# A change to a kernel

A Trainium2 kernel in raw Bass. Each change is traced through the code before it is run; then its result is given, and at the end why.

## The inputs

From the reference program:

~~~python
kernel_name = 'mk_decoder_postln_d2_seqx_r4_151b4e'
~~~

The reference program's inputs, by name, type and shape:

~~~text
x: float32 [16, 128, 512]
ctx_2048: float32 [16, 128, 512]
L0_attn_wq_down: float32 [512, 192]
L0_attn_q_norm_w: float32 [192]
L0_attn_wq_up: float32 [192, 2048]
L0_attn_wq_rope: float32 [192, 1024]
L0_attn_wkv_down: float32 [512, 128]
L0_attn_kv_norm_w: float32 [128]
L0_attn_wkv_up: float32 [128, 4096]
L0_attn_wk_rope: float32 [512, 64]
L0_attn_wo: float32 [2048, 512]
L0_xattn_W_q: float32 [128, 512]
L0_xattn_W_kv: float32 [128, 1024]
L0_xattn_W_out: float32 [512, 128]
L0_xattn_b_out: float32 [128]
L0_ffn_in_gamma: float32 [512]
L0_ffn_in_beta: float32 [512]
L0_ffn_agg_w: float32 [512, 512]
L0_ffn_agg_b: float32 [512]
L0_ffn_pn_gamma: float32 [512]
L0_ffn_pn_beta: float32 [512]
L0_ffn_d1_w: float32 [512, 2048]
L0_ffn_d1_b: float32 [2048]
L0_ffn_d2_w: float32 [2048, 512]
L0_ffn_d2_b: float32 [512]
L0_ffn_bc_w: float32 [512, 512]
L0_ffn_bc_b: float32 [512]
L0_ffn_gate_w: float32 [512, 512]
L0_ffn_gate_b: float32 [512]
L0_ffn_out_gamma: float32 [512]
L0_ffn_out_beta: float32 [512]
L1_attn_Wq: float32 [512, 512]
L1_attn_bq: float32 [512]
L1_attn_Wk: float32 [512, 512]
L1_attn_bk: float32 [512]
L1_attn_Wv: float32 [512, 512]
L1_attn_bv: float32 [512]
L1_attn_Wo: float32 [512, 512]
L1_attn_bo: float32 [512]
L1_xattn_w: float32 [512]
L1_xattn_u: float32 [512]
L1_ffn_w1: float32 [2048, 512]
L1_ffn_w2: float32 [512, 2048]
~~~

## The kernel

This version passes the check below. Parts that the changes do not touch are left out, as marked.

~~~python
from contextlib import ExitStack
import concourse.bass as bass
from concourse import mybir
F32 = mybir.dt.float32
F32R = mybir.dt.float32r
BF16 = mybir.dt.bfloat16
ACT = mybir.ActivationFunctionType
ALU = mybir.AluOpType
X = mybir.AxisListType.X
B, T, D = 16, 128, 512
NC = D // 128
H0, QR, KVR, DN, DR = 16, 192, 128, 128, 64
# ... lines 13 to 16 left out
class Bank:
    def __init__(self, ctx, nc, name, uses, shared=None):
        self.t = shared.t if shared else ctx.enter_context(nc.psum_tensor(name, [128, 512], F32))
        self.filled = ctx.enter_context(nc.semaphore(name + "_filled"))
        self.drained = ctx.enter_context(nc.semaphore(name + "_drained"))
        self.order = {u: n for n, (u, _) in enumerate(uses)}
        self.before = {}
# ... lines 24 to 27 left out
        self.after = {u: self.before[u] + parts for u, parts in uses}
# ... lines 29 to 35 left out
class Steps:
    def __init__(self, ctx, nc, name, steps):
        self.sem = ctx.enter_context(nc.semaphore(name))
# ... lines 39 to 50 left out
def wait_apart(eng, sem, value, tick):
    eng.wait_ge(sem, value)
    eng.sem_inc(tick, 1)
def reciprocal_deviation(pool, moments, at, steps, b, var, rstd, power, eps, tick, one="eps", two="rstd"):
    wait_apart(pool, moments, at, tick)
# ... lines 56 to 58 left out
def layer0_attention(nc, dram):
    with ExitStack() as ctx:
        def sb(name, shape, dt=F32):
            return ctx.enter_context(nc.sbuf_tensor(name, shape, dt))
        def sem(name):
            return ctx.enter_context(nc.semaphore(name))
        ident = sb("ident", [128, 128])
# ... lines 66 to 84 left out
        with ExitStack() as prep:
# ... lines 86 to 88 left out
            wo = prep.enter_context(nc.sbuf_tensor("wo", [128, H0, D], F32))
            fold = [prep.enter_context(nc.psum_tensor(f"fold{i}", [128, 512], F32)) for i in range(8)]
            a_in = prep.enter_context(nc.semaphore("absorb_inputs_loaded"))
            vo_in = prep.enter_context(nc.semaphore("output_inputs_loaded"))
            folded = prep.enter_context(nc.semaphore("fold_filled"))
            kept = prep.enter_context(nc.semaphore("fold_drained"))
# ... lines 95 to 97 left out
            def _(sp):
# ... lines 99 to 102 left out
                sp.dma_start(wo[:], dram["wo0"]).then_inc(vo_in, 16)
# ... lines 104 to 110 left out
            def _(pool):
                pool.memset(ident[:], 0.0).then_inc(made, 1)
# ... lines 113 to 115 left out
                pool.affine_select(out=ident[:], in_=ident[:], compare_op=ALU.not_equal, fill=1.0, base=0,
# ... lines 117 to 120 left out
            def _(pe):
# ... lines 122 to 129 left out
                for h in range(H0):
                    pe.wait_ge(kept, h + 1)
                    pe.matmul(fold[h % 8][:], wvT[:, h, :], wo[:, h, :], start=True, stop=True).then_inc(folded, 1)
# ... lines 133 to 261 left out
        def _(pe):
            def first(b):
                return isinstance(b, int) and b == 0
            def attn(b, s, ended):
                if s == XT:
                    pe.wait_ge(x_in, b * 16 + 16)
                    pe.wait_ge(at.drained, at.empty(b, "x"))
                    for c in range(NC):
                        mm = pe.transpose(at.t[:, c * 128:(c + 1) * 128], xin[:, c * 128:(c + 1) * 128], ident[:])
# ... lines 271 to 278 left out
                if s == CT:
# ... lines 280 to 282 left out
                    for c in range(2):
                        pe.transpose(at.t[0:QC, c * 128:(c + 1) * 128], lat[:, c * QC:(c + 1) * QC], ident[:])
                    pe.transpose(at.t[:, 256:384], kvc[:], ident[:])
                    pe.transpose(at.t[:, 384:512], kr[:], ident[:]).then_inc(at.filled, 1)
# ... lines 287 to 320 left out
                if s in PT:
# ... lines 322 to 326 left out
                    for j in range(4):
                        mm = pe.transpose(at.t[:, j * 128:(j + 1) * 128], pa[:, g % 2, j * 128:(j + 1) * 128], ident[:])
# ... lines 329 to 371 left out
            def turn(b, t):
# ... lines 373 to 375 left out
                for m in range(4):
                    mm = pe.transpose(bank.t[:, m * 128:(m + 1) * 128], px[:, t % 4, m * 128:(m + 1) * 128], ident[:])
# ... lines 378 to 732 left out
            def slots(before, b, ahead):
                for t in range(TX):
                    if t + 1 < TX and b is not None:
                        norm(b, t + 1)
                    if t + 1 == TX and ahead is not None:
                        norm(ahead, 0)
                    if t == YB_SUM and before is not None:
                        finish(before)
                    if ahead is not None:
                        attn(ahead, t)
            slots(None, None, 0)
            slots(None, 0, 1)
            with pool.Fori(1, B - 1) as b:
                slots(b - 1, b, b + 1)
            slots(B - 2, B - 1, None)
            finish(B - 1)
MAGIC = 12582912.0
HID = 2048
# ... lines 751 to 757 stand in the diff
        d1 = sb("d1", [128, NC, HID])
        d2 = sb("d2", [128, NH, D])
        sq_w = sb("square_weight", [128, NC, D])
        small = {n: sb(n, [B, D]) for n in ("ing", "inb", "aggb", "png", "pnb", "d2b", "bcb")}
        d1b = sb("d1b", [B, HID])
        th = sb("th", [B, D])
        tb = sb("tb", [B, D])
        t = sb("t", [B, D])
        tT = sb("tT", [128, NC, B])
        h = sb("h", [B, HID])
        hT = sb("hT", [128, NH, B])
        st = sb("st", [B, 8])
        rs = sb("rs", [B, 1])
        power = sb("powerb", [B, 1])
        ones = sb("ones", [128, 128])
        ws = sb("ws", [128, HID])
        ws2 = sb("ws2", [128, HID])
        dg2 = sb("dg2", [128, 128])
        wb = sb("wb", [128, HID], BF16)
        dg = sb("dg", [128, D])
        wsum = sb("wsum", [128, 4])
# ... lines 779 to 785 stand in the diff
            pool_s = Steps(c, nc, "first_gpsimd", "power ones eps rstd")
            pe_s = Steps(c, nc, "first_tensor", "t agg")
            tp = c.enter_context(nc.psum_tensor("tp", [128, 512], F32))
            ps = c.enter_context(nc.psum_tensor("ps", [128, 512], F32))
            block = c.enter_context(nc.Block())
            @block.sync
            def _(sp):
# ... lines 793 to 804 stand in the diff
                pool.memset(ones[:], 1.0).then_inc(*pool_s.did("ones"))
                pool.wait_ge(dve_s.sem, dve_s.at(0, "moments"))
                pool.tensor_scalar(rs[:], st[:, 7:8], 1e-6, 1.0, ALU.add, ALU.mult).then_inc(*pool_s.did("eps"))
                pool.wait_ge(pool_s.sem, pool_s.at(0, "eps"))
# ... lines 809 to 815 stand in the diff
                dve.wait_ge(pool_s.sem, pool_s.at(0, "rstd"))
                dve.tensor_scalar(t[:], th[:], st[:, 6:7], rs[:, 0:1], ALU.subtract, ALU.mult)\
                    .then_inc(*dve_s.did("normed"))
                dve.wait_ge(dve_s.sem, dve_s.at(0, "normed"))
                dve.tensor_tensor(t[:], t[:], small["ing"][:], ALU.mult).then_inc(*dve_s.did("scaled"))
                dve.wait_ge(dve_s.sem, dve_s.at(0, "scaled"))
                dve.tensor_tensor(t[:], t[:], small["inb"][:], ALU.add).then_inc(*dve_s.did("t"))
                dve.wait_ge(pe_s.sem, pe_s.at(0, "agg"))
                dve.tensor_tensor(th[:], ps[0:B, :], small["aggb"][:], ALU.add).then_inc(*dve_s.did("th"))
            @block.scalar
            def _(act):
                act.wait_ge(pe_s.sem, pe_s.at(0, "t"))
                act.activation(tT[:].rearrange("p c m -> p (c m)"), tp[:, 0:NC * B], ACT.Copy)\
                    .then_inc(*act_s.did("tT"))
            @block.tensor
            def _(pe):
                pe.wait_ge(dve_s.sem, dve_s.at(0, "t"))
                for n in range(NC):
# ... lines 834 to 839 stand in the diff
        with ExitStack() as c:
            act_s = Steps(c, nc, "steps_scalar", "g0 g1 w1b g2 w2b g3")
            dve_s = Steps(c, nc, "steps_vector", "stats moments normed scaled t biased "
                          "sum1 mean1 inv1 a10 a11 a12 a13 shift1 diag1 sum2 mean2 inv2 a2 shift2 diag2")
            pool_s = Steps(c, nc, "steps_gpsimd", "eps rstd")
            pe_tick = c.enter_context(nc.semaphore("tensor_waits"))
            w1_in = c.enter_context(nc.semaphore("w1_rows_loaded"))
            w2_in = c.enter_context(nc.semaphore("w2_rows_loaded"))
            start = c.enter_context(nc.semaphore("staging_free"))
            tt = Bank(c, nc, "tt", [("t", 1)])
            ht = Bank(c, nc, "ht", [(f"h{n}", 1) for n in range(4)])
            hb = [Bank(c, nc, "ha", [("h0", 1), ("h2", 1)]), Bank(c, nc, "hb", [("h1", 1), ("h3", 1)])]
            dy = Bank(c, nc, "dy", [("y", 1)])
            tw = Bank(c, nc, "tw", [(f"a{n}", 1) for n in range(4)] + [(f"b{n}", 1) for n in range(4)])
            ts = Bank(c, nc, "ts", [("a", 1), ("b", 1)])
            banks = [tt, ht, *hb, dy, tw, ts]
            twb = tw.t[:].bitcast(BF16)[:, 0:512]
# ... lines 857 to 862 stand in the diff
                                 dram["w1"][bass.ds(k, 1)].rearrange("o p j n -> (o p) j n")).then_inc(w1_in, 16)
                    sp.dma_start(ws2[:], dram["w2"][bass.ds(k, 1)].rearrange("o p n -> (o p) n")).then_inc(w2_in, 16)
            @block.gpsimd
            def _(pool):
                with pool.Fori(0, K_STEPS) as k:
                    reciprocal_deviation(pool, dve_s.sem, dve_s.at(k, "moments"), pool_s, k, st[:, 7:8], rs[:],
                                         power[:], 1e-6, tick)
            @block.vector
            def _(dve):
# ... lines 872 to 878 stand in the diff
                    cols = slice(n * D, (n + 1) * D)
                    dve.wait_ge(dve_s.sem, dve_s.at(k, "biased"))
                    dve.tensor_tensor(h[:, cols], bank.t[0:B, :], d1b[:, cols], ALU.add).then_inc(bank.drained, 1)
                with dve.Fori(0, K_STEPS) as k:
                    dve.wait_ge(dy.drained, k * 1 + START)
                    dve.bn_stats(st[:, 0:6], th[:]).then_inc(*dve_s.did("stats"))
                    wait_apart(dve, dve_s.sem, dve_s.at(k, "stats"), tick2)
                    dve.bn_aggr(st[:, 6:8], st[:, 0:6]).then_inc(*dve_s.did("moments"))
                    dve.wait_ge(pool_s.sem, pool_s.at(k, "rstd"))
                    dve.tensor_scalar(t[:], th[:], st[:, 6:7], rs[:, 0:1], ALU.subtract, ALU.mult)\
                        .then_inc(*dve_s.did("normed"))
                    dve.wait_ge(dve_s.sem, dve_s.at(k, "normed"))
                    dve.tensor_tensor(t[:], t[:], small["png"][:], ALU.mult).then_inc(*dve_s.did("scaled"))
                    dve.wait_ge(dve_s.sem, dve_s.at(k, "scaled"))
                    dve.tensor_tensor(t[:], t[:], small["pnb"][:], ALU.add).then_inc(*dve_s.did("t"))
                    dve.tensor_tensor(tb[:], th[:], small["d2b"][:], ALU.add).then_inc(*dve_s.did("biased"))
                    dve.wait_ge(w1_in, k * 16 + 16)
                    rows = ws[:].rearrange("p (j n) -> p j n", j=4)
# ... lines 897 to 907 left out
                    dve.tensor_tensor(dg[:].rearrange("p (j n) -> p j n", j=4), spread(ident[:], 4),
# ... lines 909 to 924 left out
                    dve.tensor_scalar(dg2[:], ident[:], wscale[:, 0:1], None, ALU.mult).then_inc(*dve_s.did("diag2"))
                    hidden(k, 2)
                    for j in range(4):
                        dve.wait_ge(tw.filled, tw.full(k, f"a{j}"))
                        dve.tensor_copy(W["w1q"][:, :, bass.ds(k * 512 + j * 128, 128)],
# ... lines 930 to 934 left out
            def _(act):
# ... lines 936 to 943 left out
                with act.Fori(0, K_STEPS) as k:
# ... lines 945 to 955 left out
                    act.activation(W["s1"][:, bass.ds(k * 512, 512)], ts.t[:], ACT.Copy).then_inc(ts.drained, 1)
# ... lines 957 to 960 left out
                    for n in range(4):
                        act.wait_ge(tw.filled, tw.full(k, f"b{n}"))
                        act.activation(W["w2q"][:, 4 * n:4 * n + 4, bass.ds(k * 128, 128)],
                                       twb.rearrange("p (c n) -> p c n", c=4), ACT.Copy).then_inc(tw.drained, 1)
                    act.wait_ge(ts.filled, ts.full(k, "b"))
                    act.activation(W["s2"][:, bass.ds(k * 128, 128)], ts.t[:, 0:128], ACT.Copy).then_inc(ts.drained, 1)
                    turned(k, 3)
                    act.wait_ge(ts.drained, ts.read(k, "b"))
                    act.sem_inc(start, 1)
            @block.tensor
            def _(pe):
                def up(k, n):
                    bank = hb[n % 2]
                    pe.wait_ge(bank.drained, bank.empty(k, f"h{n}"))
                    for c_ in range(NC):
                        mm = pe.matmul(bank.t[0:B, :], tT[:, c_, :], d1[:, c_, n * D:(n + 1) * D],
                                       start=(c_ == 0), stop=(c_ == NC - 1))
                    mm.then_inc(bank.filled, 1)
                def down(k, n):
                    pe.wait_ge(act_s.sem, act_s.at(k, f"g{n}"))
                    wait_apart(pe, ht.drained, ht.empty(k, f"h{n}"), pe_tick)
                    for j in range(4):
                        mm = pe.transpose(ht.t[:, j * B:(j + 1) * B], h[:, (4 * n + j) * 128:(4 * n + j + 1) * 128],
                                          ident[0:B, 0:B])
                    mm.then_inc(ht.filled, 1)
                    pe.wait_ge(ht.drained, ht.read(k, f"h{n}"))
# ... lines 987 to 992 stand in the diff
                        mm.then_inc(dy.filled, 1)
                def ternary(k, which, view):
                    for n in range(4):
                        pe.wait_ge(tw.drained, tw.empty(k, f"{which}{n}"))
# ... lines 997 to 1003 stand in the diff
                    for n in range(NC):
                        mm = pe.transpose(tt.t[:, n * B:(n + 1) * B], t[:, n * 128:(n + 1) * 128], ident[0:B, 0:B])
                    mm.then_inc(tt.filled, 1)
                    pe.wait_ge(tt.drained, tt.read(k, "t"))
                    up(k, 0)
                    up(k, 1)
                    down(k, 0)
                    up(k, 2)
                    down(k, 1)
                    pe.wait_ge(act_s.sem, act_s.at(k, "w1b"))
                    ternary(k, "a", lambda n, j: wb[:, n * D + j * 128:n * D + (j + 1) * 128])
                    pe.wait_ge(dve_s.sem, dve_s.at(k, "diag1"))
                    pe.wait_ge(ts.drained, ts.empty(k, "a"))
                    pe.matmul(ts.t[:], ones[:], dg[:], start=True, stop=True).then_inc(ts.filled, 1)
                    up(k, 3)
                    down(k, 2)
                    pe.wait_ge(act_s.sem, act_s.at(k, "w2b"))
                    ternary(k, "b", lambda n, j: wb[:, (4 * n + j) * 128:(4 * n + j + 1) * 128])
# ... lines 1022 to 1025 left out
        with ExitStack() as c:
            steps = Steps(c, nc, "last_steps", "turned tT bc summed halved")
            bc_in = c.enter_context(nc.semaphore("bc_loaded"))
            out = c.enter_context(nc.semaphore("half_broadcast_stored"))
# ... lines 1030 to 1034 left out
            def _(sp):
                sp.dma_start(sq_w[:], dram["bc"]).then_inc(bc_in, 16)
                sp.wait_ge(steps.sem, steps.at(0, "halved"))
                sp.dma_start(dram["hb"], t[:]).then_inc(out, 16)
                sp.wait_ge(out, 16)
            @block.tensor
            def _(pe):
                for n in range(NC):
                    mm = pe.transpose(tp[:, n * B:(n + 1) * B], th[:, n * 128:(n + 1) * 128], ident[0:B, 0:B])
                mm.then_inc(*order["turned"])
                pe.wait_ge(bc_in, 16)
                pe.wait_ge(steps.sem, steps.at(0, "tT"))
                for n in range(NC):
                    mm = pe.matmul(ps[0:B, :], tT[:, n, :], sq_w[:, n, :], start=(n == 0), stop=(n == NC - 1))
                mm.then_inc(*order["bc"])
            @block.vector
            def _(dve):
                dve.wait_ge(steps.sem, steps.at(0, "turned"))
                dve.tensor_copy(tT[:].rearrange("p c m -> p (c m)"), tp[:, 0:NC * B]).then_inc(*order["tT"])
                dve.wait_ge(steps.sem, steps.at(0, "bc"))
                dve.tensor_tensor(t[:], ps[0:B, :], small["bcb"][:], ALU.add).then_inc(*order["summed"])
# ... lines 1056 to 1069 stand in the diff
        power = sb("power2", [128, 1])
        wreset = sb("wreset", [128, NC, T])
        reset = sb("reset", [128, NC, T])
        x2 = sb("x2t", [128, D])
        hb = sb("hbt", [128, D])
        xT = sb("xTt", [128, NC, 128])
        tg = sb("tg", [128, D])
        r3 = sb("r3", [128, D])
        st = sb("st3", [128, 8])
        rs = sb("rs3", [128, 1])
        st4 = sb("st4", [128, 8])
        rs4 = sb("rs4", [128, 1])
        x3b = sb("x3b", [128, D])
        r4 = sb("r4", [128, D])
        x3T = sb("x3Tt", [128, NC, 128])
        qT = sb("qT1", [128, 4, 128])
        kT = sb("kT1", [128, 4, 128])
        v = sb("v1", [128, D])
# ... lines 1088 to 1106 left out
        r5 = sb("r5", [128, D])
        x5 = sb("x5", [128, D])
        st5 = sb("st5", [128, 8])
        rs5 = sb("rs5", [128, 1])
        sc = sb("sc", [128, 8])
        tq = sb("tq", [128, D])
        hmax = sb("hmax", [128, 4])
        xq = sb("xq", [128, D], BF16)
        xqT = sb("xqT", [128, NC, 128], BF16)
        h = sb("h1", [128, HID])
        hq = sb("hq", [128, HID], BF16)
        hqT = sb("hqT", [128, NH, 128], BF16)
        e = Bank(ctx, nc, "e", [("x2T", 1), ("gate", 1)])
        f = [Bank(ctx, nc, "f0", [("x3T", 1), ("s0", 1), ("p0", 1), ("o", 1), ("y", 1)]),
             Bank(ctx, nc, "f1", [("q", 1), ("s1", 1), ("p1", 1)]),
             Bank(ctx, nc, "f2", [("k", 1), ("s2", 1), ("p2", 1)]),
             Bank(ctx, nc, "f3", [("v", 1), ("s3", 1), ("p3", 1)])]
        kv = Bank(ctx, nc, "kv", [("kT", 1), ("vT", 1)])
# ... lines 1125 to 1130 stand in the diff
        A1 = Steps(ctx, nc, "stage1_scalar", "tanh")
        P1 = Steps(ctx, nc, "stage1_gpsimd", "epsf rstdf og ob eps3 rstd3")
        D2 = Steps(ctx, nc, "stage2_vector", "max0 max1 max2 max3 inv0 inv1 inv2 inv3 stats moments x4")
        A2 = Steps(ctx, nc, "stage2_scalar", "exp0 exp1 exp2 exp3")
        P2 = Steps(ctx, nc, "stage2_gpsimd", "x3b norm0 norm1 norm2 norm3 eps rstd")
        D3 = Steps(ctx, nc, "stage3_vector", "on no a e a2 e2 e2v p q ap num aq den inv y")
        A3 = Steps(ctx, nc, "stage3_scalar", "x4r expo expn")
        P3 = Steps(ctx, nc, "stage3_gpsimd", "uk before wo ev")
        D4 = Steps(ctx, nc, "stage4_vector", "stats moments x5 amax clip inv127 s127 m127 round bound "
                   "hm0 hm1 hm2 hm3 hmax hclip hinv hs127 hm127 hround0 hbound0 hround1 hbound1 scaled stats6 moments6 out")
        A4 = Steps(ctx, nc, "stage4_scalar", "xq g0 g1 g2 g3 hq0 hq1")
        P4 = Steps(ctx, nc, "stage4_gpsimd", "eps rstd eps6 rstd6")
        SLOTS = 9
        def pipeline(eng, stages):
            def iteration(i):
                for s in range(SLOTS):
                    for lead, stage in stages:
                        if not isinstance(i, int) or 0 <= i + lead < B:
                            stage(i + lead, s)
            for i in range(-4, 0):
                iteration(i)
            with eng.Fori(0, B - 4) as i:
                iteration(i)
            for i in range(B - 4, B):
                iteration(i)
        def first(b):
            return isinstance(b, int) and b == 0
        block = ctx.enter_context(nc.Block())
        def row(name, b):
# ... lines 1160 to 1171 stand in the diff
                sp.dma_start(tile[:], dram[n]).then_inc(weights_in, 16)
            def next_x2(b, s):
                if s == 1 and not (isinstance(b, int) and b == B - 1):
                    sp.wait_ge(D1_.sem, D1_.at(b, "x2sum"))
                    sp.wait_ge(x2_in, b * 16 + 16)
                    sp.dma_start(x2[:], row("x2", b + 1)).then_inc(x2_in, 16)
                    sp.wait_ge(hb_in, b * 16 + 16)
                    sp.dma_start(hb[:], dram["hb"][bass.ds(b + 1, 1), :].to_broadcast([128, D])).then_inc(hb_in, 16)
            def next_ctx(b, s):
                if s == 1 and not (isinstance(b, int) and b == B - 1):
                    sp.wait_ge(kv.filled, kv.full(b, "vT"))
                    sp.wait_ge(cx_in, b * 16 + 16)
                    sp.dma_start(cx[:], row("ctx", b + 1)).then_inc(cx_in, 16)
            def store(b, s):
                if s == 8:
                    sp.wait_ge(D4.sem, D4.at(b, "out"))
                    sp.dma_start(row("out", b), r5[:]).then_inc(stored, 16)
            pipeline(sp, ((0, store), (1, next_ctx), (3, next_x2)))
            sp.wait_ge(stored, B * 16 + START)
        @block.tensor
        def _(pe):
            def turn(bank, use, b, src, to=None):
# ... lines 1194 to 1196 left out
                for c in range(4):
                    mm = pe.transpose(dst[:, c * 128:(c + 1) * 128], src[:, c * 128:(c + 1) * 128],
                                      identb[:] if half else ident[:])
                mm.then_inc(bank.filled, 1)
            def stage1(b, s):
# ... lines 1202 to 1204 left out
                if s == 6:
                    pe.wait_ge(e.drained, e.read(b, "x2T"))
                    for c in range(NC):
                        mm = pe.matmul(e.t[:], xT[:, c, :], gate[:, c, :], start=(c == 0), stop=(c == NC - 1))
                    mm.then_inc(e.filled, 1)
            def stage2a(b, s):
# ... lines 1211 to 1213 left out
                if s == 5:
                    pe.wait_ge(f[0].drained, f[0].read(b, "x3T"))
                    for bank, use, w in ((f[1], "q", wq), (f[2], "k", wk)):
# ... lines 1217 to 1223 left out
                    for c in range(NC):
                        mm = pe.matmul(f[3].t[:], x3T[:, c, :], wv[:, c, :], start=(c == 0), stop=(c == NC - 1))
# ... lines 1226 to 1230 left out
                        pe.wait_ge(f[j].drained, f[j].empty(b, f"s{j}"))
                        r = slice(j * D1, (j + 1) * D1)
                        for m in range(4):
                            mm = pe.matmul(f[j].t[:, m * 128:(m + 1) * 128], qT[r, m, :], kT[r, m, :], start=True, stop=True)
                        mm.then_inc(f[j].filled, 1)
            def stage2b(b, s):
                if s in (0, 1):
                    for j in (2 * s, 2 * s + 1):
                        pe.wait_ge(P2.sem, P2.at(b, f"norm{j}"))
                        turn(f[j], f"p{j}", b, p[:, j, :])
                if s == 1:
                    pe.wait_ge(f[0].drained, f[0].empty(b, "o"))
                    for j in range(4):
                        pe.wait_ge(f[j].drained, f[j].read(b, f"p{j}"))
                        for m in range(4):
                            n = (4 * m + j) * D1
                            mm = pe.matmul(f[0].t[j * D1:(j + 1) * D1, m * 128:(m + 1) * 128], v[:, n:n + D1],
                                           pT[:, j, m * 128:(m + 1) * 128], start=True, stop=True)
# ... lines 1249 to 1254 stand in the diff
            def stage3(b, s):
                if s == 0:
                    pe.wait_ge(D2.sem, D2.at(b, "x4"))
                    turn(kv, "kT", b, x4[:])
                if s == 1:
                    pe.wait_ge(cx_in, b * 16 + 16)
                    turn(kv, "vT", b, cx[:])
            def stage4(b, s):
                if s == 0:
                    pe.wait_ge(D3.sem, D3.at(b, "y"))
                    turn(g[0], "wkv", b, no[:])
                if s == 2:
                    pe.wait_ge(A4.sem, A4.at(b, "xq"))
                    turn(g[1], "xq", b, xq[:])
                if s in (3, 4):
                    if s == 3:
                        pe.wait_ge(g[1].drained, g[1].read(b, "xq"))
                    for n in (2 * s - 6, 2 * s - 5):
                        bank = g[n % 2]
                        pe.wait_ge(bank.drained, bank.empty(b, f"h{n}"))
                        for c in range(NC):
                            mm = pe.matmul(bank.t[:], xqT[:, c, :], W["w1q"][:, c, n * D:(n + 1) * D],
                                           start=(c == 0), stop=(c == NC - 1))
                        mm.then_inc(bank.filled, 1)
                if s == 6:
                    for n in range(4):
                        pe.wait_ge(A4.sem, A4.at(b, f"hq{n // 2}"))
                        turn(g[n % 2], f"t{n}", b, hq[:, n * D:(n + 1) * D])
                if s == 7:
                    pe.wait_ge(g[1].drained, g[1].read(b, "t3"))
                    pe.wait_ge(g[0].drained, g[0].empty(b, "y"))
# ... lines 1286 to 1292 stand in the diff
            def drain(bank, use, b, out, **kw):
                act.wait_ge(bank.filled, bank.full(b, use))
                src = bank.t[:].bitcast(BF16)[:, 0:D] if out.dtype == BF16 else bank.t[:]
                act.activation(out, src, ACT.Copy, **kw).then_inc(bank.drained, 1)
            def flat(t):
                return t.rearrange("p c m -> p (c m)")
            def stage1(b, s):
                if s == 5:
                    drain(e, "x2T", b, flat(xT[:]))
                if s == 6:
                    act.wait_ge(e.drained, e.read(b, "gate"))
                    act.activation(tg[:], tg[:], ACT.Tanh, scale=0.5).then_inc(*A1.did("tanh"))
            def stage2a(b, s):
                if s == 4:
                    drain(f[0], "x3T", b, flat(x3T[:]))
                if s == 5:
                    drain(f[3], "v", b, v[:])
                if s == 7:
                    for j in range(4):
# ... lines 1312 to 1342 left out
                if s == 6:
                    for n in range(2):
                        act.wait_ge(D4.sem, D4.at(b, f"hbound{n}"))
                        act.activation(hq[:, n * HID // 2:(n + 1) * HID // 2], h[:, n * HID // 2:(n + 1) * HID // 2], ACT.Copy,
                                       bias=-MAGIC).then_inc(*A4.did(f"hq{n}"))
                    for n in (0, 2):
                        drain(g[0], f"t{n}", b, flat(hqT[:, 4 * n:4 * n + 4, :]))
            pipeline(act, ((0, stage4), (1, stage3), (2, stage2b), (3, stage2a), (4, stage1)))
        @block.gpsimd
        def _(pool):
            cst = Steps(ctx, nc, "constants_gpsimd", "power causal reset w z mask r resets")
            pool.memset(power[:], -0.5).then_inc(*cst.did("power"))
            pool.memset(causal[:], 0.0).then_inc(*cst.did("causal"))
            pool.memset(reset[:], 0.0).then_inc(*cst.did("reset"))
            pool.memset(on[:, 0:1], 0.0).then_inc(*cst.did("w"))
            pool.memset(pn[:, 0:1], 0.0)
            pool.memset(qn[:, 0:1], 0.0).then_inc(*cst.did("z"))
            pool.wait_ge(cst.sem, cst.at(0, "z"))
# ... lines 1361 to 1367 stand in the diff
            pool.wait_ge(cst.sem, cst.at(0, "resets"))
            pool.sem_inc(set_up, 1)
            def stage1(b, s):
                if s == 7:
                    reciprocal_deviation(pool, D1_.sem, D1_.at(b, "moments"), P1, b, st[:, 7:8], rs[:], power[:], 1e-6,
                                         tick, "epsf", "rstdf")
                if s == 8:
                    pool.wait_ge(D1_.sem, D1_.at(b, "normed"))
                    pool.tensor_tensor(r3[:], r3[:], rows["og"][:], ALU.mult).then_inc(*P1.did("og"))
                    pool.wait_ge(P1.sem, P1.at(b, "og"))
                    pool.tensor_tensor(r3[:], r3[:], rows["ob"][:], ALU.add).then_inc(*P1.did("ob"))
            def stage1b(b, s):
                if s == 1:
                    reciprocal_deviation(pool, D1_.sem, D1_.at(b, "moments3"), P1, b, st[:, 7:8], rs[:], power[:], 1e-5,
                                         tick, "eps3", "rstd3")
            def stage2a(b, s):
                if s == 4:
                    pool.wait_ge(D1_.sem, D1_.at(b, "x3"))
# ... lines 1386 to 1388 left out
                if s == 7:
                    for j in range(4):
                        wait_apart(pool, D2.sem, D2.at(b, f"inv{j}"), tick)
# ... lines 1392 to 1395 left out
            def stage2b(b, s):
                if s == 2:
                    reciprocal_deviation(pool, D2.sem, D2.at(b, "moments"), P2, b, st4[:, 7:8], rs4[:], power[:], 1e-5,
                                         tick)
            def stage3(b, s):
# ... lines 1401 to 1405 left out
                if s == 1:
# ... lines 1407 to 1409 left out
                    pool.wait_ge(P3.sem, P3.at(b, "before"))
                    pool.tensor_tensor(a2[:, 0, :].rearrange("p (c t) -> p c t", c=NC),
                                       ob_[:].rearrange("p (c t) -> p c t", c=NC),
                                       cols["ww"][:].rearrange("p (c o) -> p c o", o=1).to_broadcast([128, NC, T]),
                                       ALU.add).then_inc(*P3.did("wo"))
                if s == 3:
                    pool.wait_ge(A3.sem, A3.at(b, "expo"))
                    pool.tensor_tensor(uk[:], ae[:, 1, :], vv[:], ALU.mult).then_inc(*P3.did("ev"))
            def stage4(b, s):
                if s == 0:
                    reciprocal_deviation(pool, D4.sem, D4.at(b, "moments"), P4, b, st5[:, 7:8], rs5[:], power[:], 1e-5,
                                         tick, "eps", "rstd")
                if s == 7:
                    reciprocal_deviation(pool, D4.sem, D4.at(b, "moments6"), P4, b, st5[:, 7:8], rs5[:], power[:], 1e-5,
                                         tick, "eps6", "rstd6")
            pipeline(pool, ((0, stage4), (1, stage3), (2, stage2b), (3, stage1b), (3, stage2a), (4, stage1)))
        @block.vector
        def _(dve):
# ... lines 1428 to 1434 stand in the diff
            def each(ap):
                return ap.rearrange("p (c o) -> p c o", o=1).to_broadcast([128, 4, 128])
            def moments(steps, b, tile, stats, one, two):
                dve.bn_stats(stats[:, 0:6], tile).then_inc(*steps.did(one))
                wait_apart(dve, steps.sem, steps.at(b, one), tick2)
                dve.bn_aggr(stats[:, 6:8], stats[:, 0:6]).then_inc(*steps.did(two))
            def after(steps, b, step):
                dve.wait_ge(steps.sem, steps.at(b, step))
            def stage1(b, s):
                if s == 6:
                    dve.wait_ge(e.filled, e.full(b, "gate"))
                    dve.tensor_tensor(tg[:], e.t[:], rows["gb"][:], ALU.add).then_inc(e.drained, 1)
                if s == 7:
                    dve.wait_ge(A1.sem, A1.at(b, "tanh"))
                    dve.wait_ge(hb_in, b * 16 + 16)
                    if not first(b):
                        dve.wait_ge(f[0].filled, f[0].full(b - 1, "x3T"))
                        dve.wait_ge(P2.sem, P2.at(b - 1, "x3b"))
# ... lines 1453 to 1503 left out
            def stage3(b, s):
# ... lines 1505 to 1511 left out
                if s == 2:
                    dve.wait_ge(P3.sem, P3.at(b, "before"))
# ... lines 1514 to 1519 left out
                    dve.wait_ge(P3.sem, P3.at(b, "wo"))
# ... lines 1521 to 1544 left out
            def stage4(b, s):
# ... lines 1546 to 1578 left out
                if s in (3, 4):
                    for n in (2 * s - 6, 2 * s - 5):
                        bank = g[n % 2]
                        dve.wait_ge(bank.filled, bank.full(b, f"h{n}"))
                        dve.scalar_tensor_tensor(h[:, n * D:(n + 1) * D], bank.t[:], sc[:, 3:4],
                                                 W["s1"][:, n * D:(n + 1) * D], ALU.mult, ALU.mult).then_inc(bank.drained, 1)
# ... lines 1585 to 1597 left out
                                        g[1].t[:].bitcast(BF16)[:, 0:D]).then_inc(g[1].drained, 1)
                if s == 7:
                    dve.wait_ge(g[0].filled, g[0].full(b, "y"))
                    dve.wait_ge(stored, b * 16 + START)
                    dve.scalar_tensor_tensor(r5[:], g[0].t[:], sc[:, 7:8], W["s2"][:], ALU.mult, ALU.mult)\
                        .then_inc(g[0].drained, 1)
                    dve.wait_ge(g[0].drained, g[0].read(b, "y"))
                    dve.tensor_tensor(r5[:], r5[:], x5[:], ALU.add).then_inc(*D4.did("scaled"))
                    after(D4, b, "scaled")
                    moments(D4, b, r5[:], st5, "stats6", "moments6")
                if s == 8:
                    dve.wait_ge(P4.sem, P4.at(b, "rstd6"))
                    dve.tensor_scalar(r5[:], r5[:], st5[:, 6:7], rs5[:, 0:1], ALU.subtract, ALU.mult).then_inc(*D4.did("out"))
            pipeline(dve, ((0, stage4), (1, stage3), (2, stage2b), (3, stage1b), (3, stage2a), (4, stage1)))
def build(nc, dram):
    layer0_attention(nc, dram)
    with ExitStack() as ctx:
        def sb(name, shape, dt=F32):
# ... lines 1616 to 1621 stand in the diff
        tick2 = ctx.enter_context(nc.semaphore("vector_waits2"))
        with ExitStack() as c:
            made = c.enter_context(nc.semaphore("identities_made"))
            block = c.enter_context(nc.Block())
            @block.gpsimd
            def _(pool):
                pool.memset(ident[:], 0.0).then_inc(made, 1)
                pool.memset(identb[:], 0.0).then_inc(made, 1)
                pool.wait_ge(made, 2)
# ... lines 1631 to 1638 stand in the diff
    rows = lambda w: np.ascontiguousarray(w.reshape(-1, 128, w.shape[1]).transpose(1, 0, 2))
    up = a["L0_attn_wkv_up"].reshape(KVR, H0, DN + 128)
    freq = np.float32(1.0) / np.float32(10000.0) ** (np.arange(0, DR, 2, dtype=np.float32) / np.float32(DR))
    angle = np.outer(np.arange(T, dtype=np.float32), freq)
    scale = np.float32(1.0) / np.sqrt(np.float32(DN + DR))
    cos, sin = np.cos(angle), np.sin(angle)
    out = {
        "x": a["x"], "ctx": a["ctx_2048"],
        "wd": rows(np.concatenate([a["L0_attn_wq_down"], a["L0_attn_wkv_down"], a["L0_attn_wk_rope"]], axis=1)),
        "wqT": a["L0_attn_wq_up"].reshape(QR, H0, DN).transpose(2, 1, 0),
        "wkT": up[:, :, :DN].transpose(2, 1, 0),
        "wvT": up[:, :, DN:].transpose(2, 1, 0),
        "wo0": a["L0_attn_wo"].reshape(H0, 128, D).transpose(1, 0, 2),
        "wqr": a["L0_attn_wq_rope"].reshape(2, QC, H0 * DR).transpose(1, 0, 2),
        "qnw": a["L0_attn_q_norm_w"].reshape(2, QC).T,
        "kvnw": a["L0_attn_kv_norm_w"].reshape(KVR, 1),
        "cosk": cos, "sink": sin,
        "cosq": np.tile(np.repeat((cos * scale).T, 2, axis=0), (2, 1)),
# ... lines 1657 to 1663 left out
    out.update({
# ... lines 1665 to 1668 left out
        "agg": rows(a["L0_ffn_agg_w"]), "bc": rows(a["L0_ffn_bc_w"]), "gate": rows(a["L0_ffn_gate_w"]),
        "d1": rows(a["L0_ffn_d1_w"]), "d2": rows(a["L0_ffn_d2_w"]),
        "w1": a["L1_ffn_w1"].reshape(K_STEPS, 4, 128, D).transpose(0, 2, 1, 3),
        "w2": a["L1_ffn_w2"].reshape(K_STEPS, 128, HID),
        "wq1": rows(a["L1_attn_Wq"].T), "wk1": rows(a["L1_attn_Wk"].T), "wv1": rows(a["L1_attn_Wv"].T),
        "wo1": rows(a["L1_attn_Wo"].T),
# ... lines 1675 to 1683 left out
    dram = {k: nc.dram_tensor(f"dram_{k}_in", v.shape, mybir.dt.from_np(v.dtype), kind="ExternalInput").ap()
            for k, v in arrays.items()}
# ... lines 1686 to 1691 left out
~~~

## The check

Each version is built for the chip and then run in the instruction-level simulator with its race detector on. The run must end, and the outputs must be finite and agree with the reference within bounds. A version can fail by a data race, a semaphore race, a deadlock, NaN or inf, wrong values, a read of memory that it has not written, or a refusal by the build. The simulator fills memory that was never written with NaN and refuses most reads of bytes that still belong to an earlier tile.

## Change 1, to the kernel above

~~~diff
--- before.py
+++ after.py
@@ -751,7 +751,7 @@
 NH = HID // 128
 K_STEPS = 4
 NEVER = -1.0e38
-def thought(nc, dram, W, ident, identb, tick, tick2):
+def thought(nc, dram, W, ident, identb, tick, tick2, second_in):
     with ExitStack() as ctx:
         def sb(name, shape, dt=F32):
             return ctx.enter_context(nc.sbuf_tensor(name, shape, dt))
@@ -779,7 +779,10 @@
         wscale = sb("wscale", [128, 4])
         winv = sb("winv", [128, 4])
         weights_in = ctx.enter_context(nc.semaphore("thought_weights_loaded"))
-        d_in = ctx.enter_context(nc.semaphore("step_weights_loaded"))
+        d_in = ctx.enter_context(nc.semaphore("step_vectors_loaded"))
+        agg_in = ctx.enter_context(nc.semaphore("agg_loaded"))
+        d1_in = ctx.enter_context(nc.semaphore("d1_loaded"))
+        d2_in = ctx.enter_context(nc.semaphore("d2_loaded"))
         with ExitStack() as c:
             act_s = Steps(c, nc, "first_scalar", "tT")
             dve_s = Steps(c, nc, "first_vector", "stats moments normed scaled t th")
@@ -793,12 +796,12 @@
                 sp.dma_start(th[:], dram["x2"][:, T - 1, :]).then_inc(weights_in, 16)
                 for n in ("ing", "inb", "aggb"):
                     sp.dma_start(small[n][:], dram[n].to_broadcast([B, D])).then_inc(weights_in, 16)
-                sp.dma_start(sq_w[:], dram["agg"]).then_inc(weights_in, 16)
-                sp.dma_start(d1[:], dram["d1"]).then_inc(d_in, 16)
-                sp.dma_start(d2[:], dram["d2"]).then_inc(d_in, 16)
+                sp.dma_start(sq_w[:], dram["agg"]).then_inc(agg_in, 16)
                 for n in ("png", "pnb", "d2b", "bcb"):
                     sp.dma_start(small[n][:], dram[n].to_broadcast([B, D])).then_inc(d_in, 16)
                 sp.dma_start(d1b[:], dram["d1b"].to_broadcast([B, HID])).then_inc(d_in, 16)
+                sp.dma_start(d1[:], dram["d1"]).then_inc(d1_in, 16)
+                sp.dma_start(d2[:], dram["d2"]).then_inc(d2_in, 16)
             @block.gpsimd
             def _(pool):
                 pool.memset(power[:], -0.5).then_inc(*pool_s.did("power"))
@@ -809,7 +812,7 @@
                 pool.tensor_tensor(rs[:], rs[:], power[:], ALU.pow).then_inc(*pool_s.did("rstd"))
             @block.vector
             def _(dve):
-                dve.wait_ge(weights_in, 80)
+                dve.wait_ge(weights_in, 64)
                 dve.bn_stats(st[:, 0:6], th[:]).then_inc(*dve_s.did("stats"))
                 dve.wait_ge(dve_s.sem, dve_s.at(0, "stats"))
                 dve.bn_aggr(st[:, 6:8], st[:, 0:6]).then_inc(*dve_s.did("moments"))
@@ -834,6 +837,7 @@
                     mm = pe.transpose(tp[:, n * B:(n + 1) * B], t[:, n * 128:(n + 1) * 128], ident[0:B, 0:B])
                 mm.then_inc(*pe_s.did("t"))
                 pe.wait_ge(act_s.sem, act_s.at(0, "tT"))
+                pe.wait_ge(agg_in, 16)
                 for n in range(NC):
                     mm = pe.matmul(ps[0:B, :], tT[:, n, :], sq_w[:, n, :], start=(n == 0), stop=(n == NC - 1))
                 mm.then_inc(*pe_s.did("agg"))
@@ -857,6 +861,8 @@
             block = c.enter_context(nc.Block())
             @block.sync
             def _(sp):
+                for n in ("gate", "wq1", "wk1", "wv1"):
+                    sp.dma_start(W[n][:], dram[n]).then_inc(second_in, 16)
                 with sp.Fori(0, K_STEPS) as k:
                     sp.wait_ge(start, k + 1)
                     sp.dma_start(ws[:].rearrange("p (j n) -> p j n", j=4),
@@ -872,7 +878,7 @@
                 for bank in banks:
                     dve.engine_nop().then_inc(bank.drained, START)
                 dve.engine_nop().then_inc(start, 1)
-                dve.wait_ge(d_in, 112)
+                dve.wait_ge(d_in, 80)
                 def hidden(k, n):
                     bank = hb[n % 2]
                     dve.wait_ge(bank.filled, bank.full(k, f"h{n}"))
@@ -987,6 +993,8 @@
                     if n == 0:
                         pe.wait_ge(dy.drained, dy.empty(k, "y"))
                     for j in range(4):
+                        if n == 0 and j == 0:
+                            pe.wait_ge(d2_in, 16)
                         mm = pe.matmul(dy.t[0:B, :], hT[:, 4 * n + j, :], d2[:, 4 * n + j, :],
                                        start=(n == 0 and j == 0), stop=(n == 3 and j == 3), skip_group_check=True)
                     if n == 3:
@@ -997,7 +1005,7 @@
                         for j in range(4):
                             mm = pe.transpose(twb[:, j * 128:(j + 1) * 128], view(n, j), identb[:])
                         mm.then_inc(tw.filled, 1)
-                pe.wait_ge(d_in, 112)
+                pe.wait_ge(d1_in, 16)
                 with pe.Fori(0, K_STEPS) as k:
                     pe.wait_ge(dve_s.sem, dve_s.at(k, "t"))
                     wait_apart(pe, tt.drained, tt.empty(k, "t"), pe_tick)
@@ -1056,14 +1064,14 @@
                 dve.wait_ge(steps.sem, steps.at(0, "summed"))
                 dve.tensor_scalar(t[:], t[:], 0.5, None, ALU.mult).then_inc(*order["halved"])
 H1, D1 = 16, 32
-def second_layer(nc, dram, W, ident, identb, tick, tick2):
+def second_layer(nc, dram, W, ident, identb, tick, tick2, second_in):
     with ExitStack() as ctx:
         def sb(name, shape, dt=F32):
             return ctx.enter_context(nc.sbuf_tensor(name, shape, dt))
         def sem(name):
             return ctx.enter_context(nc.semaphore(name))
-        gate = sb("gate", [128, NC, D])
-        wq, wk, wv, wo = (sb(n, [128, NC, D]) for n in ("wq1", "wk1", "wv1", "wo1"))
+        gate, wq, wk, wv = (W[n] for n in ("gate", "wq1", "wk1", "wv1"))
+        wo = sb("wo1", [128, NC, D])
         rows = {n: sb(n, [128, D]) for n in ("gb", "og", "ob", "bo")}
         cols = {n: sb(n, [128, 4]) for n in ("bq", "bk", "bv", "wu", "ww")}
         causal = sb("causal2", [128, 128])
@@ -1125,6 +1133,7 @@
         g = [Bank(ctx, nc, "g0", [("wkv", 1), ("h0", 1), ("h2", 1), ("t0", 1), ("t2", 1), ("y", 1)]),
              Bank(ctx, nc, "g1", [("xq", 1), ("h1", 1), ("h3", 1), ("t1", 1), ("t3", 1)])]
         weights_in = sem("second_weights_loaded")
+        wo_in = sem("output_matrix_loaded")
         set_up = sem("recurrence_tables_made")
         x2_in, hb_in, cx_in, stored = sem("x2_loaded"), sem("half_broadcast_loaded"), sem("ctx2_loaded"), sem("out_stored")
         D1_ = Steps(ctx, nc, "stage1_vector", "gsum mixed stats moments normed x2sum stats3 moments3 x3")
@@ -1160,12 +1169,10 @@
             return dram[name][bass.ds(b, 1)].rearrange("o p n -> (o p) n") if not isinstance(b, int) else dram[name][b]
         @block.sync
         def _(sp):
-            names = [(gate, "gate"), (wq, "wq1"), (wk, "wk1"), (wv, "wv1"), (wo, "wo1")]
             sp.dma_start(x2[:], dram["x2"][0]).then_inc(x2_in, 16)
+            sp.dma_start(wo[:], dram["wo1"]).then_inc(wo_in, 16)
             sp.dma_start(hb[:], dram["hb"][0:1, :].to_broadcast([128, D])).then_inc(hb_in, 16)
             sp.dma_start(cx[:], dram["ctx"][0]).then_inc(cx_in, 16)
-            for tile, name in names:
-                sp.dma_start(tile[:], dram[name]).then_inc(weights_in, 16)
             for n, tile in rows.items():
                 sp.dma_start(tile[:], dram[n].to_broadcast([128, D])).then_inc(weights_in, 16)
             for n, tile in cols.items():
@@ -1249,6 +1256,7 @@
                     mm.then_inc(f[0].filled, 1)
                 if s == 2:
                     pe.wait_ge(f[0].drained, f[0].read(b, "o"))
+                    pe.wait_ge(wo_in, 16)
                     for c in range(NC):
                         mm = pe.matmul(f[0].t[:], oT[:, c, :], wo[:, c, :], start=(c == 0), stop=(c == NC - 1))
                     mm.then_inc(f[0].filled, 1)
@@ -1286,7 +1294,7 @@
                     for c in range(NH):
                         mm = pe.matmul(g[0].t[:], hqT[:, c, :], W["w2q"][:, c, :], start=(c == 0), stop=(c == NH - 1))
                     mm.then_inc(g[0].filled, 1)
-            pe.wait_ge(weights_in, 14 * 16)
+            pe.wait_ge(second_in, 4 * 16)
             pipeline(pe, ((1, stage3), (2, stage2b), (3, stage2a), (4, stage1), (0, stage4)))
         @block.scalar
         def _(act):
@@ -1361,7 +1369,7 @@
             pool.affine_select(out=causal[:], in_=causal[:], compare_op=ALU.is_ge, fill=MASKED, base=0,
                                pattern=[[-1, 128]], channel_multiplier=1).then_inc(*cst.did("mask"))
             pool.memset(reset[:, :, 0:1], NEVER).then_inc(*cst.did("r"))
-            pool.wait_ge(weights_in, 14 * 16)
+            pool.wait_ge(weights_in, 9 * 16)
             pool.wait_ge(cst.sem, cst.at(0, "r"))
             pool.tensor_tensor(wreset[:], reset[:], cols["ww"][:].rearrange("p (c o) -> p c o", o=1)
                                .to_broadcast([128, NC, T]), ALU.add).then_inc(*cst.did("resets"))
@@ -1428,7 +1436,7 @@
             for bank in [e, *f, kv, *g]:
                 dve.engine_nop().then_inc(bank.drained, START)
             dve.engine_nop().then_inc(stored, START)
-            dve.wait_ge(weights_in, 14 * 16)
+            dve.wait_ge(weights_in, 9 * 16)
             dve.wait_ge(set_up, 1)
             def wide(ap):
                 return ap.rearrange("p (c t) -> p c t", c=4)
@@ -1616,6 +1624,8 @@
             return ctx.enter_context(nc.sbuf_tensor(name, shape, dt))
         W = {"w1q": sb("w1q", [128, NC, HID], BF16), "w2q": sb("w2q", [128, NH, D], BF16),
              "s1": sb("s1", [128, HID]), "s2": sb("s2", [128, D])}
+        W.update({n: sb(n, [128, NC, D]) for n in ("gate", "wq1", "wk1", "wv1")})
+        second_in = ctx.enter_context(nc.semaphore("second_matrices_loaded"))
         ident = sb("identf", [128, 128])
         identb = sb("identb", [128, 128], BF16)
         tick = ctx.enter_context(nc.semaphore("gpsimd_waits2"))
@@ -1631,8 +1641,8 @@
                 for m in (ident, identb):
                     pool.affine_select(out=m[:], in_=m[:], compare_op=ALU.not_equal, fill=1.0, base=0,
                                        pattern=[[-1, 128]], channel_multiplier=1).then_inc(made, 1)
-        thought(nc, dram, W, ident, identb, tick, tick2)
-        second_layer(nc, dram, W, ident, identb, tick, tick2)
+        thought(nc, dram, W, ident, identb, tick, tick2, second_in)
+        second_layer(nc, dram, W, ident, identb, tick, tick2, second_in)
 def layouts(i):
     import numpy as np
     a = {k: np.asarray(v) for k, v in i.items()}
~~~

### Trace

1. Hunks in order.
 - `thought` gains the parameter `second_in`.
 - New semaphores `agg_in`, `d1_in` and `d2_in`; `d_in` is renamed.
 - First block, SP: `sq_w` counts on `agg_in`, `d1` on `d1_in`, `d2` on `d2_in`; the five small vectors stay on `d_in`.
 - First block, vector: `weights_in` wait 80 becomes 64.
 - First block, PE: new wait `agg_in` 16.
 - Main block, SP: four DMAs into `W[n]` on `second_in`.
 - Main block, vector: `d_in` wait 112 becomes 80.
 - `down`: wait `d2_in` 16 before the first `d2` matmul. PE before the loop: `d1_in` 16 replaces `d_in` 112.
 - `second_layer`: four matrices come from `W`; `wo` keeps its own tile, with `wo_in`.
 - Second layer, SP: matrix loads removed, `wo` load moved up. PE waits `wo_in` at slot 2 and `second_in` 64 before its pipeline. Pool and vector wait `weights_in` 144 instead of 224.
 - `build`: `W` gains four [128, 4, 512] fp32 tiles, and `second_in` is made there.

2. Space in `thought`, since 32 KiB more now lives across it. All its allocations from `d1` to `winv` are printed. Bytes per partition:
 - Outer: `w1q` 16384, `w2q` 16384, `s1` 8192, `s2` 2048, four matrices 4 × 8192 = 32768, `ident` 512, `identb` 256. Sum 76544.
 - `d1` 32768, `d2` 32768, `sq_w` 8192, seven `small` 14336, `d1b` 8192. Sum 96256.
 - `th`, `tb`, `t` 6144, `tT` 256, `h` 8192, `hT` 1024, `st` 32, `rs` 4, `power` 4. Running 111912.
 - `ones` 512, `ws` 8192, `ws2` 8192, `dg2` 512, `wb` 4096, `dg` 2048, `wsum`/`wscale`/`winv` 48. Running 135512.
 - Total 76544 + 135512 = 212056. The Trainium skill's SBUF page gives 224 KiB less 16 KiB of DMA scratch, about 208 KiB = 212992. That leaves about 800 bytes. Could rounding of small tiles overflow it? Six tiles are under 128 bytes (`st`, `rs`, `power` and three of 16). Even rounding each up to 128 adds 768 − 88 = 680, giving 212736. It still fits, narrowly.

3. Space in `second_layer`: before, five 8 KiB matrices were local. Now four are in `W` and `wo` is local, so the total is unchanged.

4. First-block counts. `weights_in` receives `th`, `ing`, `inb`, `aggb`: 4 × 16 = 64, matching `dve.wait_ge(weights_in, 64)`. The full total is waited for, so no subset of completions can meet it. `sq_w` is read only by PE, behind `pe.wait_ge(agg_in, 16)`.

5. Later overwrite of `sq_w` by `sp.dma_start(sq_w[:], dram["bc"])`. Is it ordered behind the agg load and its readers? PE observed `agg_in`, its matmul increments `pe_s` "agg", the vector engine waits for that, and two block boundaries follow. Ordered.

6. `d_in`: `png`, `pnb`, `d2b`, `bcb` give 64, plus `d1b` 16, making 80. The vector wait is 80, before `hidden` reads `d1b` and before the loop reads `small`. `bcb` is read in the last block by the same engine, after that wait. PE lost its `d_in` wait, but reads none of these vectors.

7. PE and `d1`: `pe.wait_ge(d1_in, 16)` stands before the Fori, and `up(k, 0)` is the first reader. PE and `d2`: each trip runs `up 0, up 1, down 0`, and `down(k, 0)` is where n == 0 and j == 0 insert `pe.wait_ge(d2_in, 16)`. At k = 0 it holds PE until the load lands; at k = 1 to 3 the value is already 16. Every later `d2` read (n = 1..3) follows on PE. Could the added wait close a cycle? `d2_in` depends only on an SP DMA issued in the first block with nothing before it that waits. No cycle.

8. Two waits in a row before a matmul: the new pairs are `act_s` "tT" then `agg_in`, `dy.drained` then `d2_in`, and `f[0].drained` then `wo_in`. All end in a plain wait and a matmul, as PE does with `diag1` then `ts.drained`. Only order matters here, and both conditions must hold before the matmul.

9. Prefetch into `W`. The DMAs sit before the SP Fori, and no engine in `thought` touches those four tiles: the loop writes `W["w1q"]`, `s1`, `w2q`, `s2`. Shapes: `rows(...)` of a 512 × 512 matrix gives (128, 4, 512), equal to the tile, fp32 as before. Keys `gate`, `wq1`, `wk1`, `wv1` exist in the layouts. The bytes belonged to layer-0 tiles, whose context closed and whose blocks ended, and the identity block lies between.

10. These DMAs may be unfinished when `thought` exits. Can their tile or semaphore be reused? Both are entered in the `build` context, so both outlive the exit. The only reader is PE, behind `pe.wait_ge(second_in, 4 * 16)` = 64, the sum of four increments of 16. Everything thought-local (`d1`, `d2`, vectors) was waited for in full, so reusing those bytes in the second layer is ordered.

11. Second-layer counts. `weights_in` now gets rows `gb`, `og`, `ob`, `bo` = 4 and cols `bq`, `bk`, `bv`, `wu`, `ww` = 5, so 9 × 16 = 144. The old 14 was these plus five matrices. Pool waits 144 before `cols["ww"]`, and the vector engine before its pipeline.

12. PE previously waited for all 14, and ScalarE has no weights wait between `def _(act):` and `def drain`. Did ScalarE lean on PE's wait for a row or column? Its earliest work is the `x2T` drain, a plain copy with no bias. Next, `tanh` waits `e.drained` of "gate", which the vector engine increments after its 144 wait. `x3T`, `v` and the rest descend from vector's `x3`, also after that wait. Lines 1312 to 1342 are unseen, but any ScalarE work of stage 2 onward inherits the 144 through this chain.

13. `wo`: one DMA of 16 on `wo_in`; its only printed reader is stage2b s == 2, directly behind `pe.wait_ge(wo_in, 16)`. The projection thus cannot read it early. `x2_in`, `hb_in` and `cx_in` keep their counts, since `wo` uses its own semaphore. The names `gate` and `wq1` to `wv1` are no longer declared locally, so none is declared twice.

14. Weighing. Every changed constant matches its set of increments, and each moved load has a wait on its consuming engine. The riskiest access is PE's read of the prefetched matrices across the phase change, closed by `pe.wait_ge(second_in, 4 * 16)`. The remaining doubt is the margin of about 800 bytes, which by the sum in step 2 holds. The forecast is a pass.

Verdict before the run: it passes the check (chance of passing: 88 in 100).

### Result

The version passed the check.

## Why change 1 passed

A near version read memory that it had not written, or went out of bounds:

~~~text
RuntimeError: Attempt to read data for sbuf tensor wo1 (id: 103) accessed memory that's potentially conflicting with
  - d1 (line 757, 
~~~

From that version to this one:

~~~diff
--- before.py
+++ after.py
@@ -1134,4 +1134,5 @@
              Bank(ctx, nc, "g1", [("xq", 1), ("h1", 1), ("h3", 1), ("t1", 1), ("t3", 1)])]
         weights_in = sem("second_weights_loaded")
+        wo_in = sem("output_matrix_loaded")
         set_up = sem("recurrence_tables_made")
         x2_in, hb_in, cx_in, stored = sem("x2_loaded"), sem("half_broadcast_loaded"), sem("ctx2_loaded"), sem("out_stored")
@@ -1170,4 +1171,5 @@
         def _(sp):
             sp.dma_start(x2[:], dram["x2"][0]).then_inc(x2_in, 16)
+            sp.dma_start(wo[:], dram["wo1"]).then_inc(wo_in, 16)
             sp.dma_start(hb[:], dram["hb"][0:1, :].to_broadcast([128, D])).then_inc(hb_in, 16)
             sp.dma_start(cx[:], dram["ctx"][0]).then_inc(cx_in, 16)
@@ -1255,4 +1257,5 @@
                 if s == 2:
                     pe.wait_ge(f[0].drained, f[0].read(b, "o"))
+                    pe.wait_ge(wo_in, 16)
                     for c in range(NC):
                         mm = pe.matmul(f[0].t[:], oT[:, c, :], wo[:, c, :], start=(c == 0), stop=(c == NC - 1))
~~~

The easiest place to break is `wo`. The change removes the `names` loop that loaded all five matrices and prefetches only four into `W`. `wo = sb("wo1", [128, NC, D])` stays local to `second_layer`, so it gets bytes that `thought` has released.

In this version `sp.dma_start(wo[:], dram["wo1"]).then_inc(wo_in, 16)` fills it. `pe.wait_ge(wo_in, 16)` stands before its only printed reader, the `oT`/`wo` matmul. The near version lacks the semaphore, the load and the wait. Its message says that a read of `wo1` met memory potentially conflicting with `d1`, a tile of `thought`; that matmul is likely the read. In the kernel before the change, the pair `(wo, "wo1")` in `names` and PE's `weights_in` wait of 14 * 16 did both jobs.

The other four matrices live in the `build` context, are loaded by four DMAs on `second_in`, and are read by PE only after 4 * 16. The remaining counts match their loads: 64, 80, 144, and 16 each for `agg_in`, `d1_in` and `d2_in`.

The deciding rule comes from the message: a tile on an earlier tile's bytes, as `wo1` on those of `d1`, needs its own write before a matmul reads it. The Trainium skill's DMA page adds that only the full completion count shows that the data landed. Without the load, the projection on a chip would multiply by leftover bytes; not run.

The trace in hindsight. The forecast was right. Step 13 decided it: it names the one DMA that fills `wo` and the wait directly before its reader. It does not say whose bytes `wo1` reuses; the message names `d1`. The space sum recounts to 76544 + 135512 = 212056 bytes, under about 212,800, and the pass settles that it fits. The counts 64, 80, 64 on `second_in` and 144 also recount. Step 9 on the former owner of the `W` bytes, and step 12 on ScalarE's stages 2 onward, rest partly on left-out lines. Steps 5, 9 and 10 take ordering at block ends for granted.

To carry over. When a loop that loads several tiles is removed because most of them are prefetched elsewhere, list every tile it loaded and find, for each, the new write and the full-count wait before its first read. A tile left local to the later phase may hold the earlier phase's bytes.
